# A change to a kernel

A Trainium2 kernel in raw Bass. Each change is traced through the code before it is run; then its result is given, and at the end why.

## The inputs

From the reference program:

~~~python
kernel_name = 'mk_dlrm_tower_d1_rec_r8_0c36bf'
~~~

The reference program's inputs, by name, type and shape:

~~~text
dense_ctx: float32 [2048, 16]
ids: int32 [2048, 16]
tbl_0: float32 [12500, 16]
tbl_1: float32 [1250, 16]
tbl_2: float32 [1000, 16]
tbl_3: float32 [1250, 16]
tbl_4: float32 [12500, 16]
tbl_5: float32 [125000, 16]
tbl_6: float32 [125000, 16]
tbl_7: float32 [125000, 16]
tbl_8: float32 [1250, 16]
tbl_9: float32 [1000, 16]
tbl_10: float32 [12500, 16]
tbl_11: float32 [1000, 16]
tbl_12: float32 [1250, 16]
tbl_13: float32 [12500, 16]
tbl_14: float32 [1250, 16]
tbl_15: float32 [1250, 16]
r_x0: float32 [2048, 39, 16]
W_top1: float32 [272, 512]
b_top1: float32 [512]
W_top2: float32 [512, 256]
b_top2: float32 [256]
W_top3: float32 [256, 1]
L0_rec_w: float32 [16, 16, 16]
L0_rec_alpha: float32 [624, 16]
L0_rec_hv: float32 [16, 16, 1]
~~~

## The kernel

This version passes the check below.

~~~python
from contextlib import ExitStack
import numpy as np
import concourse.bass as bass
from concourse import mybir
F32 = mybir.dt.float32
F32R = mybir.dt.float32r
F16 = mybir.dt.float16
BF16 = mybir.dt.bfloat16
I32 = mybir.dt.int32
U8 = mybir.dt.uint8
ALU = mybir.AluOpType
ACT = mybir.ActivationFunctionType
AX_X = mybir.AxisListType.X
P = 128
VOCAB = [12500, 1250, 1000, 1250, 12500, 125000, 125000, 125000, 1250, 1000, 12500, 1000, 1250, 12500, 1250, 1250]
B, F, H, D, K = 2048, 39, 16, 16, 16
S = len(VOCAB)
REP = F
FLAT = S * D
N1, N2, DC = 512, 256, 16
PARTS = 2
LOOKED_UP = [1, 3, 8, 12, 14, 15, 2, 9, 11]
GATHERED = [0, 4, 5, 6, 7, 10, 13]
NL, NG = len(LOOKED_UP), len(GATHERED)
LAST = NL - 1
OUTER = LOOKED_UP[:LAST]
REST = [n for n in range(NL) if VOCAB[LOOKED_UP[n]] > 8 * P]
REST_TILES = [REST[0:4], REST[4:6]]
STEPS = [0, 1, 2, 3, "rest0", 4, 5, "rest1", 6, 7, 8]
NSTEP = len(STEPS)
REST_AT = [STEPS.index("rest0"), STEPS.index("rest1")]
STEP_OF = [STEPS.index(n) for n in range(NL)]
TABLES_OF = [(0, 5), (5, 9)]
STEPS_OF = [(0, 6), (6, 11)]
LAST_STEP = STEP_OF[LAST]
BATCHES = [[(0, 3), (3, 2)], [(5, 2), (7, 2)]]
DISTANCES = [(0, n) for n, _ in BATCHES[1]] + [(q, n) for q in range(1, 4) for part in BATCHES for n, _ in part]
GB = 256
GROUPS = B // GB
TPG = GB // P
QB = 512
QUARTERS = B // QB
NDIG = NL * B // P
UNIT = 8 * GB
RING = 6
HH = 2
LU = -(-H // HH)
def first_f(i):
    return REP * i // FLAT
def last_f(i):
    return (REP * i + REP - 1) // FLAT
def pair_tables():
    outer = [(first_f(s * D + d), s * D + d) for s in OUTER for d in range(D)]
    inner = [(first_f(s * D + d), s * D + d) for s in GATHERED + [LOOKED_UP[LAST]] for d in range(D)]
    extra = [(last_f(i), i) for i in range(FLAT) if last_f(i) != first_f(i)]
    left = extra * HH
    left = left + [(-1, -1)] * (P - len(left))
    return outer, inner, left, len(extra)
PAIRS_O, PAIRS_G, PAIRS_L, NX = pair_tables()
LROWS = NX * HH
TILE_ORDER = [0, 2, 1]
LOADED = 80
def left_blocks():
    return sorted({(h // HH, h // 2) for h in range(H)})
LBLOCKS = left_blocks()
NLB = len(LBLOCKS)
def slots(f, i):
    t0 = max(REP * i, FLAT * f) - FLAT * f
    t1 = min(REP * i + REP, FLAT * f + FLAT) - FLAT * f
    n0, n1 = t0 // D, (t1 - 1) // D
    first = (n0, t0 - n0 * D, min(D, t1 - n0 * D))
    last = (n1, 0, t1 - n1 * D) if n1 > n0 else None
    return first, last, list(range(n0 + 1, n1))
def alpha_rows():
    rows = np.full((3, 4, P), F * S)
    ranges = np.zeros((D, 3, 3, P), np.float32)
    for t, pairs in enumerate((PAIRS_O, PAIRS_G, PAIRS_L)):
        for p, (f, i) in enumerate(pairs):
            if f < 0:
                continue
            first, last, whole = slots(f, i)
            rows[t, 0, p] = f * S + first[0]
            ranges[first[1]:first[2], t, 0, p] = 1
            if last:
                rows[t, 1, p] = f * S + last[0]
                ranges[last[1]:last[2], t, 1, p] = 1
            for w, n in enumerate(whole):
                rows[t, 2 + w, p] = f * S + n
            ranges[:, t, 2, p] = 1
    return rows, ranges
CONST = {}
def const_columns():
    at = 0
    for name, n in (("low", 1), ("minus_low", 1), ("high", 1), ("high_rest", 1), ("part", HH), ("b2", 2), ("w3", 2),
                    ("alpha", 3 * 4 * K), ("fold", 2 * 32), ("fold_rest", 4 * 32), ("fold_last", 32), ("spread_g", P),
                    ("spread_o", P), ("ident", P)):
        CONST[name] = slice(at, at + n)
        at += n
    return at
NCONST = const_columns()
NROWS = CONST["fold"].start
def shape_constants():
    c = np.zeros((P, NCONST), np.float32)
    p = np.arange(P)
    c[:, CONST["low"]] = p[:, None]
    c[:, CONST["minus_low"]] = -p[:, None]
    c[:, CONST["high"]] = p[:, None] // D
    c[:, CONST["high_rest"]] = 8 + p[:, None] % 32 // D
    hh = np.zeros((P, HH))
    hh[np.arange(LROWS), np.arange(LROWS) // NX] = 1
    c[:, CONST["part"]] = hh
    fold = np.zeros((P, 2, 32))
    rest = np.zeros((P, 4, 32))
    for t in range(2):
        fold[p, t, 16 * t + p % D] = 1
    for n, (tile, at) in {n: (tile, at) for tile, ns in enumerate(REST_TILES) for at, n in enumerate(ns)}.items():
        r = 32 * at + np.arange(32)
        rest[r, n // 2, 16 * (n % 2) + r % D] = 1
    c[:, CONST["fold"]] = fold.reshape(P, -1)
    c[:, CONST["fold_rest"]] = rest.reshape(P, -1)
    last = np.zeros((P, 32))
    last[p, D + p % D] = 1
    c[:, CONST["fold_last"]] = last
    for name, pairs in (("spread_g", PAIRS_G), ("spread_o", PAIRS_O)):
        m = np.zeros((P, P))
        where = {i: r for r, (_, i) in enumerate(pairs)}
        for r, (_, i) in enumerate(PAIRS_L):
            if i in where:
                m[where[i], r] = 1
        c[:, CONST[name]] = m
    c[:, CONST["ident"]] = np.eye(P)
    return c
def dlrm_tower(nc, ids_l, ids_g, small_tables, tables, x0_main, x0_left, dense_t, w_hv, ranges, w1z, w1d, w2, consts,
               low_d, high_d, y):
    with ExitStack() as ctx:
        def sb(name, shape, dt=F32):
            return ctx.enter_context(nc.sbuf_tensor(name, shape, dt))
        def sem(name):
            return ctx.enter_context(nc.semaphore(name))
        const = sb("const", [P, NCONST])
        warm = sb("warm", [P, 2])
        idl_sb = sb("idl_sb", [P, NDIG], I32)
        low_i = sb("low_i", [P, NDIG], I32)
        high_i = sb("high_i", [P, NDIG], I32)
        low_h = sb("low_h", [P, NDIG], U8)
        high_h = sb("high_h", [P, NDIG], U8)
        idg_sb = sb("idg_sb", [P, B // P, NG], I32)
        NT = NL * P
        parts = sb("parts", [P, PARTS, NT], F32R)
        rest_rows = sb("rest_rows", [P, len(REST) * 32])
        lows = sb("lows", [P, NL, QB], U8)
        highs = sb("highs", [P, NL, QB], U8)
        high_rest = sb("high_rest", [P, 2, QB], U8)
        distance = sb("distance", [P, 5, QB], F16)
        onehot = sb("onehot", [P, NL, QB], F32R)
        masked = sb("masked", [P, NSTEP - 1, QB])
        masked_last = sb("masked_last", [P, QB])
        e_all = sb("e_all", [P, B // P, NG * D])
        e_outer = sb("e_outer", [P, 2, QB])
        e_inner = sb("e_inner", [P, 2, GB])
        xm = sb("xm", [P, RING, 8, GB])
        xl = sb("xl", [P, 2, LU, GB])
        coef_o = sb("coef_o", [P, H, 32])
        coef_g = sb("coef_g", [P, H, 32])
        coef_l = sb("coef_l", [P, NLB, 32])
        wr_sb = sb("wr_sb", [D, K * H + K])
        range_sb = sb("range_sb", [D, 3 * 3 * P])
        wh_sb = sb("wh_sb", [D, K * H])
        term = sb("term", [P, 3, K * H])
        left_sb = sb("left_sb", [P, K, H])
        w1z_sb = sb("w1z_sb", [P, 2, N1])
        w1d_sb = sb("w1d_sb", [64, 2, P])
        dense_sb = sb("dense_sb", [64, B])
        w2_sb = sb("w2_sb", [P, N1 // P, N2])
        z_sb = sb("z_sb", [P, 2, GB])
        h1_sb = sb("h1_sb", [P, N1 // P, GB])
        h2_sb = sb("h2_sb", [P, N2 // P, GB])
        y_sb = sb("y_sb", [P, GROUPS, GB // 4])
        tab_f = xm[:, RING - 1, :, :].rearrange("p h b -> p (h b)")[:, 0:NT]
        def cc(name, *split):
            return const[:, CONST[name]]
        low_row, minus_low_row = cc("low"), cc("minus_low")
        high_row, rest_row = cc("high"), cc("high_rest")
        part_rows, ident = cc("part"), cc("ident")
        fold = cc("fold").rearrange("p (t c) -> p t c", t=2)
        fold_rest = cc("fold_rest").rearrange("p (t c) -> p t c", t=4)
        fold_last, spread_g, spread_o = cc("fold_last"), cc("spread_g"), cc("spread_o")
        b2_sb, w3_sb = cc("b2"), cc("w3")
        alpha_sb = cc("alpha").rearrange("p (t s k) -> p t s k", t=3, s=4)
        bank = [ctx.enter_context(nc.psum_tensor(f"bank{i}", [P, 512], F32)) for i in range(8)]
        look_ps = bank[0:2]
        outer_ps, inner_ps, left_ps, z_ps = bank[2:6]
        h1_ps = bank[6:8]
        h2_ps, y_ps = bank[6], bank[7]
        sum_ps = [(bank[2], bank[3]), (bank[4], bank[5]), (bank[6], bank[7])]
        idl_in = sem("idl_in")
        idg_in = sem("idg_in")
        table_in = [sem(f"table_in{j}") for j in range(3)]
        rest_rows_in = sem("rest_rows_in")
        rows_in = sem("rows_in")
        const_in = sem("const_in")
        weights_in = sem("weights_in")
        digits_ready = sem("digits_ready")
        lows_out = sem("lows_out")
        highs_out = sem("highs_out")
        lows_in = [sem(f"lows_in{i}") for i in range(2)]
        highs_in = [sem(f"highs_in{i}") for i in range(2)]
        rest_in = [sem(f"rest_in{i}") for i in range(2)]
        mlp_in = sem("mlp_in")
        xm_in = [sem(f"xm_in{i}") for i in range(RING)]
        xl_in = [sem(f"xl_in{i}") for i in range(2)]
        warm_ready = sem("warm_ready")
        ones_ready = sem("ones_ready")
        zeroed = sem("zeroed")
        first_part = sem("first_part")
        split_done = sem("split_done")
        wh_done = sem("wh_done")
        whole_added = sem("whole_added")
        summed = sem("summed")
        term_ready = sem("term_ready")
        coef_done = sem("coef_done")
        left_done = sem("left_done")
        coef_l_done = sem("coef_l_done")
        onehot_ready = [sem(f"onehot_ready{i}") for i in range(2)]
        distance_ready = sem("distance_ready")
        looked = sem("looked")
        masked_ready = sem("masked_ready")
        folded = sem("folded")
        outer_copied = sem("outer_copied")
        gathered = [sem(f"gathered{i}") for i in range(2)]
        transposed = sem("transposed")
        inner_copied = sem("inner_copied")
        left_spread = sem("left_spread")
        product_ready = sem("product_ready")
        left_ready = sem("left_ready")
        contracted = sem("contracted")
        left_contracted = sem("left_contracted")
        z_copied = sem("z_copied")
        h1_summed = sem("h1_summed")
        h1_ready = sem("h1_ready")
        h2_summed = sem("h2_summed")
        h2_ready = sem("h2_ready")
        y_summed = sem("y_summed")
        y_ready = sem("y_ready")
        stored = sem("stored")
        CHUNK = NT // 3
        def gathered_by(g):
            return 16 * TPG * NG * (g // 2 + 1)
        def main_unit(g, tile, a):
            return 4 * g + 2 * tile + a
        block = ctx.enter_context(nc.Block())
        @block.sync
        def _(sp):
            sp.dma_start(idl_sb[:, :], ids_l).then_inc(idl_in, 16)
            sp.dma_start(wr_sb[:, :], w_hv).then_inc(weights_in, 16)
            sp.dma_start(range_sb[:, :], ranges).then_inc(weights_in, 16)
            for j in range(3):
                sp.dma_start(tab_f[:, j * CHUNK:(j + 1) * CHUNK],
                             small_tables[:, j * CHUNK:(j + 1) * CHUNK]).then_inc(table_in[j], 16)
            sp.dma_start(const[:, 0:NROWS], consts[:, 0:NROWS]).then_inc(rows_in, 16)
            sp.dma_start(rest_rows[:, :], small_tables[:, NT:]).then_inc(rest_rows_in, 16)
            def load_lows(q, part):
                first, end = TABLES_OF[part]
                if q >= 1:
                    sp.wait_ge(onehot_ready[part], (end - first) * q)
                sp.dma_start(lows[:, first:end, :].rearrange("p n b -> p (n b)"),
                             low_d[q:q + 1, first * QB:end * QB].broadcast_to([P, (end - first) * QB])).then_inc(
                    lows_in[part], 16)
            def load_highs(q, part):
                first, end = TABLES_OF[part]
                if q >= 1:
                    sp.wait_ge(masked_ready, NSTEP * (q - 1) + STEPS_OF[part][1])
                sp.dma_start(highs[:, first:end, :].rearrange("p n b -> p (n b)"),
                             high_d[q:q + 1, first * QB:end * QB].broadcast_to([P, (end - first) * QB])).then_inc(
                    highs_in[part], 16)
                ns = REST_TILES[part]
                digits = high_d[q, :].rearrange("(n b) -> n b", n=NL)
                rows = digits[ns[0]:ns[-1] + 1:ns[1] - ns[0], :].unsqueeze(1).broadcast_to([len(ns), 32, QB])
                sp.dma_start(high_rest[0:32 * len(ns), part, :], rows).then_inc(rest_in[part], 16)
            def load_main(g, tile, a):
                u = main_unit(g, tile, a)
                if u >= RING:
                    sp.wait_ge(contracted, u - RING + 1)
                elif u == RING - 1:
                    sp.wait_ge(split_done, 3)
                sp.dma_start(xm[:, u % RING, :, :].rearrange("p h b -> p (h b)"), x0_main[g, tile, a]).then_inc(
                    xm_in[u % RING], 16)
            def load_left(g):
                if g >= 2:
                    sp.wait_ge(left_contracted, g - 1)
                sp.dma_start(xl[0:LOADED, g % 2, :, :].rearrange("p u b -> p (u b)"), x0_left[g]).then_inc(xl_in[g % 2], 16)
            sp.wait_ge(lows_out, 16)
            load_lows(0, 0)
            sp.wait_ge(highs_out, 16)
            load_highs(0, 0)
            load_lows(0, 1)
            load_highs(0, 1)
            sp.dma_start(const[:, NROWS:], consts[:, NROWS:]).then_inc(const_in, 16)
            for g in range(GROUPS):
                q = g // 2 + 1
                if 0 < g and q < QUARTERS:
                    load_lows(q, g % 2)
                load_main(g, 0, 0)
                load_main(g, 0, 1)
                if 0 < g and q < QUARTERS:
                    load_highs(q, g % 2)
                load_main(g, 1, 0)
                load_main(g, 1, 1)
                load_left(g)
                if g == 0:
                    load_lows(1, 0)
                    load_highs(1, 0)
            sp.wait_ge(y_ready, GROUPS)
            sp.dma_start(y.rearrange("(g q b) a -> q g (b a)", g=GROUPS, q=4), y_sb[0:97:32, :, :]).then_inc(stored, 16)
            sp.wait_ge(stored, 16)
        @block.gpsimd
        def _(pool):
            for coef in (coef_o, coef_g, coef_l):
                pool.memset(coef[:, :, :], 0.0).then_inc(zeroed, 1)
            pool.memset(masked[:, REST_AT[1], :], 0.0).then_inc(zeroed, 1)
            pool.memset(dense_sb[:, :], 1.0).then_inc(ones_ready, 1)
            pool.wait_ge(idg_in, 16)
            for g in range(GROUPS):
                if g >= 2:
                    pool.wait_ge(gathered[g % 2], gathered_by(g - 2))
                for t in range(g * TPG, (g + 1) * TPG):
                    for n, s in enumerate(GATHERED):
                        pool.indirect_dma_start(
                            out=e_all[:, t, n * D:(n + 1) * D], out_offset=None,
                            in_=tables[s], in_offset=bass.IndirectOffsetOnAxis(ap=idg_sb[:, t, n:n + 1], axis=0),
                        ).then_inc(gathered[g % 2], 16)
        @block.scalar
        def _(act):
            act.dma_start(idg_sb[:, :, :], ids_g).then_inc(idg_in, 16)
            act.wait_ge(warm_ready, 1)
            act.activation(warm[:, 1:2], warm[:, 0:1], ACT.Copy)
            act.wait_ge(digits_ready, 4)
            act.dma_start(low_d.rearrange("q (c j) -> (q c) j", j=NDIG), low_h[:, :]).then_inc(lows_out, 16)
            act.dma_start(high_d.rearrange("q (c j) -> (q c) j", j=NDIG), high_h[:, :]).then_inc(highs_out, 16)
            for j in range(3):
                cols = slice(j * CHUNK, (j + 1) * CHUNK)
                act.wait_ge(table_in[j], 16)
                act.activation(parts[:, 0, cols], tab_f[:, cols], ACT.Copy).then_inc(first_part, 1)
            def make_onehots(q, part):
                start, end = TABLES_OF[part]
                made = DISTANCES.index((q, start))
                act.wait_ge(lows_in[part], 16 * (q + 1))
                if made > 0:
                    act.wait_ge(onehot_ready[1 - part], (TABLES_OF[1 - part][1] - TABLES_OF[1 - part][0]) * (q + part))
                for first, count in BATCHES[part]:
                    act.activation(distance[:, first - start:first - start + count, :], lows[:, first:first + count, :],
                                   ACT.Abs, bias=minus_low_row).then_inc(distance_ready, 1)
                for i, (first, count) in enumerate(BATCHES[part]):
                    if q > 0:
                        act.wait_ge(looked, NSTEP * (q - 1) + max(STEP_OF[first + count - 1], REST_AT[1]) + 1)
                    act.wait_ge(distance_ready, made + i + 1)
                    act.activation(onehot[:, first:first + count, :], distance[:, first - start:first - start + count, :],
                                   ACT.Relu, scale=-1.0, bias=1.0).then_inc(onehot_ready[part], count)
            def spread_coef_l():
                act.wait_ge(left_done, 1)
                act.wait_ge(zeroed, 4)
                for h in range(H):
                    n = LBLOCKS.index((h // HH, h // 2))
                    last = act.activation(coef_l[0:LROWS, n, h % 2 * K:(h % 2 + 1) * K], left_sb[0:LROWS, :, h],
                                          ACT.Copy, scale=part_rows[0:LROWS, h % HH:h % HH + 1])
                last.then_inc(coef_l_done, 1)
            def copy_outer(q):
                act.wait_ge(folded, q + 1)
                if q >= 2:
                    act.wait_ge(left_spread, 2 * (q - 1))
                act.activation(e_outer[:, q % 2, :], outer_ps[:, :], ACT.Copy).then_inc(outer_copied, 1)
            def copy_inner(g):
                act.wait_ge(transposed, g + 1)
                if g >= 2:
                    act.wait_ge(left_spread, g - 1)
                act.activation(e_inner[:, g % 2, :], inner_ps[:, g % 2 * GB:(g % 2 + 1) * GB], ACT.Copy).then_inc(inner_copied, 1)
            def copy_z(g):
                act.wait_ge(left_contracted, g + 1)
                if g >= 1:
                    act.wait_ge(h1_summed, 2 * g)
                act.activation(z_sb[:, :, :], z_ps[:, :].rearrange("p (a b) -> p a b", a=2), ACT.Copy).then_inc(z_copied, 1)
            def relu1(m, i):
                act.wait_ge(h1_summed, 2 * m + (i + 1))
                if m >= 1:
                    act.wait_ge(h2_summed, m)
                act.activation(h1_sb[:, 2 * i:2 * i + 2, :],
                               h1_ps[i][:, :].rearrange("p (a b) -> p a b", a=2), ACT.Relu).then_inc(h1_ready, 1)
            def relu2(m):
                act.wait_ge(h2_summed, m + 1)
                if m >= 1:
                    act.wait_ge(y_summed, m)
                for a in range(2):
                    act.activation(h2_sb[:, a, :], h2_ps[:, a * GB:(a + 1) * GB], ACT.Relu,
                                   bias=b2_sb[:, a:a + 1]).then_inc(h2_ready, 1)
            def copy_y(m):
                act.wait_ge(y_summed, m + 1)
                act.activation(y_sb[:, m, :], y_ps[:, 0:GB // 4], ACT.Copy).then_inc(y_ready, 1)
            act.wait_ge(rows_in, 16)
            make_onehots(0, 1)
            spread_coef_l()
            act.wait_ge(ones_ready, 1)
            for i in range(2):
                act.dma_start(dense_sb[32 * i:32 * i + 16, :], dense_t).then_inc(mlp_in, 16)
            act.dma_start(w1d_sb[:, :, :], w1d.rearrange("p (a n) -> p a n", a=2)).then_inc(mlp_in, 16)
            act.dma_start(w1z_sb[:, :, :], w1z.rearrange("(a p) n -> p a n", p=P)).then_inc(mlp_in, 16)
            act.dma_start(w2_sb[:, :, :], w2.rearrange("(a p) n -> p a n", p=P)).then_inc(mlp_in, 16)
            copy_outer(0)
            make_onehots(1, 0)
            for g in range(GROUPS):
                copy_inner(g)
                if g > 0:
                    relu1(g - 1, 0)
                    relu1(g - 1, 1)
                q = (g + 1) // 2 + 1
                if q < QUARTERS:
                    make_onehots(q, (g + 1) % 2)
                if g % 2 == 1 and g < GROUPS - 1:
                    copy_outer(g // 2 + 1)
                if g > 0:
                    relu2(g - 1)
                copy_z(g)
                if g > 0:
                    copy_y(g - 1)
            m = GROUPS - 1
            relu1(m, 0)
            relu1(m, 1)
            relu2(m)
            copy_y(m)
        @block.vector
        def _(dve):
            dve.memset(warm[:, 0:1], 0.0).then_inc(warm_ready, 1)
            dve.wait_ge(idl_in, 16)
            dve.tensor_scalar(low_i[:, :], idl_sb[:, :], P - 1, None, ALU.bitwise_and).then_inc(digits_ready, 1)
            dve.tensor_scalar(high_i[:, :], idl_sb[:, :], 7, None, ALU.logical_shift_right).then_inc(digits_ready, 1)
            dve.wait_ge(digits_ready, 2)
            dve.tensor_copy(low_h[:, :], low_i[:, :]).then_inc(digits_ready, 1)
            dve.tensor_copy(high_h[:, :], high_i[:, :]).then_inc(digits_ready, 1)
            def rest_of(j):
                cols = slice(j * CHUNK, (j + 1) * CHUNK)
                dve.wait_ge(first_part, j + 1)
                dve.tensor_tensor(parts[:, 1, cols], tab_f[:, cols], parts[:, 0, cols], ALU.subtract).then_inc(split_done, 1)
            def multiply_weights():
                dve.wait_ge(weights_in, 32)
                dve.tensor_tensor(wh_sb[:, :].rearrange("p (k h) -> p k h", k=K),
                                  wr_sb[:, 0:K * H].rearrange("p (k h) -> p k h", k=K),
                                  wr_sb[:, K * H:].unsqueeze(2).broadcast_to([D, K, H]), ALU.mult).then_inc(wh_done, 1)
            def add_whole():
                dve.wait_ge(rows_in, 16)
                dve.tensor_tensor(alpha_sb[:, :, 2, :], alpha_sb[:, :, 2, :], alpha_sb[:, :, 3, :],
                                  ALU.add).then_inc(whole_added, 1)
            def make_coef(i):
                t = TILE_ORDER[i]
                if i == 0:
                    dve.wait_ge(whole_added, 1)
                    dve.wait_ge(zeroed, 4)
                dve.wait_ge(summed, i + 1)
                if i == 1:
                    dve.wait_ge(coef_done, 2)
                if i == 2:
                    dve.wait_ge(left_done, 1)
                one, two = sum_ps[i]
                dve.tensor_tensor(term[:, 0:2, :].rearrange("p s (k h) -> p s k h", k=K),
                                  one[:, :].rearrange("p (s k h) -> p s k h", s=2, k=K),
                                  alpha_sb[:, t, 0:2, :].unsqueeze(3).broadcast_to([P, 2, K, H]),
                                  ALU.mult).then_inc(term_ready, 1)
                dve.tensor_tensor(term[:, 2, :].rearrange("p (k h) -> p k h", k=K),
                                  two[:, 0:K * H].rearrange("p (k h) -> p k h", k=K),
                                  alpha_sb[:, t, 2, :].unsqueeze(2).broadcast_to([P, K, H]),
                                  ALU.mult).then_inc(term_ready, 1)
                dve.wait_ge(term_ready, 2 * i + 2)
                if t < 2:
                    coef = (coef_o, coef_g)[t]
                    terms = term[:, :, :].rearrange("p s (k m r) -> p r m k s", k=K, r=2)
                    for r in range(2):
                        dve.tensor_reduce(coef[:, r::2, r * K:(r + 1) * K], terms[:, r], AX_X, ALU.add).then_inc(coef_done, 1)
                else:
                    dve.tensor_reduce(left_sb[:, :, :], term[:, :, :].rearrange("p s (k h) -> p k h s", k=K), AX_X,
                                      ALU.add).then_inc(left_done, 1)
            def make_onehot(n):
                if n == 0:
                    dve.wait_ge(lows_in[0], 16)
                dve.tensor_scalar(onehot[:, n, :], lows[:, n, :], low_row, None, ALU.is_equal).then_inc(onehot_ready[0], 1)
            def take_rows(q, j):
                what = STEPS[j]
                dve.wait_ge(looked, NSTEP * q + j + 1)
                if j == 0 and q >= 1:
                    dve.wait_ge(folded, q)
                for part in range(2):
                    if j == STEPS_OF[part][0]:
                        dve.wait_ge(highs_in[part], 16 * (q + 1))
                ps = look_ps[(NSTEP * q + j) % 2]
                if what == LAST:
                    out, digits, rows, n = masked_last[:, :], highs[:, LAST, :], high_row, P
                elif what in ("rest0", "rest1"):
                    tile = REST_AT.index(j)
                    dve.wait_ge(rest_in[tile], 16 * (q + 1))
                    out, digits, rows, n = masked[:, j, :], high_rest[:, tile, :], rest_row, 32 * len(REST_TILES[tile])
                else:
                    out, digits, rows, n = masked[:, j, :], highs[:, what, :], high_row, P
                dve.scalar_tensor_tensor(out[0:n], digits[0:n], rows[0:n], ps[0:n, :], ALU.is_equal,
                                         ALU.mult).then_inc(masked_ready, 1)
            def multiply(g, tile, a):
                u = main_unit(g, tile, a)
                dve.wait_ge(xm_in[u % RING], 16 * (u // RING + 1))
                if tile == 0:
                    dve.wait_ge(outer_copied, g // 2 + 1)
                    value = outer_ps[:, g % 2 * GB:(g % 2 + 1) * GB]
                else:
                    dve.wait_ge(inner_copied, g + 1)
                    value = inner_ps[:, g % 2 * GB:(g % 2 + 1) * GB]
                x = xm[:, u % RING, :, :]
                dve.tensor_tensor(x, x, value.unsqueeze(1).broadcast_to([P, 8, GB]), ALU.mult).then_inc(product_ready, 1)
            def multiply_left(g):
                dve.wait_ge(xl_in[g % 2], 16 * (g // 2 + 1))
                dve.wait_ge(left_spread, g + 1)
                x = xl[0:LROWS, g % 2, :, :]
                dve.tensor_tensor(x, x, left_ps[0:LROWS, 0:GB].unsqueeze(1).broadcast_to([LROWS, LU, GB]),
                                  ALU.mult).then_inc(left_ready, 1)
            multiply_weights()
            rest_of(0)
            rest_of(1)
            add_whole()
            rest_of(2)
            make_coef(0)
            make_coef(1)
            make_onehot(0)
            make_onehot(1)
            for n in range(2, TABLES_OF[0][1]):
                make_onehot(n)
                take_rows(0, n - 2)
            for j in range(3, NSTEP):
                take_rows(0, j)
            make_coef(2)
            multiply(0, 0, 0)
            multiply(0, 0, 1)
            multiply(0, 1, 0)
            multiply(0, 1, 1)
            take_rows(1, 0)
            take_rows(1, 1)
            multiply_left(0)
            for j in range(2, 6):
                take_rows(1, j)
            multiply(1, 0, 0)
            multiply(1, 0, 1)
            for g in range(1, GROUPS):
                q = g // 2 + 1
                first, end = STEPS_OF[g % 2]
                more = q < QUARTERS
                multiply(g, 1, 0)
                if more:
                    take_rows(q, first)
                    take_rows(q, first + 1)
                multiply(g, 1, 1)
                if more:
                    take_rows(q, first + 2)
                    take_rows(q, first + 3)
                    if g % 2 == 1:
                        take_rows(q, first + 4)
                multiply_left(g)
                if more and g % 2 == 0:
                    take_rows(q, first + 4)
                    take_rows(q, first + 5)
                if g < GROUPS - 1:
                    multiply(g + 1, 0, 0)
                    multiply(g + 1, 0, 1)
        @block.tensor
        def _(pe):
            def sum_weights(i):
                t = TILE_ORDER[i]
                if i == 0:
                    pe.wait_ge(wh_done, 1)
                one, two = sum_ps[i]
                for s in range(3):
                    out = (one[:, 0:K * H], one[:, K * H:2 * K * H], two[:, 0:K * H])[s]
                    last = pe.matmul(out, range_sb[:, (3 * t + s) * P:(3 * t + s + 1) * P], wh_sb[:, :],
                                     start=(s != 1), stop=True, skip_group_check=True)
                last.then_inc(summed, 1)
            def look_up(q, j):
                what, at = STEPS[j], NSTEP * q + j
                if at >= 2:
                    pe.wait_ge(masked_ready, at - 1)
                ps = look_ps[at % 2]
                if what in ("rest0", "rest1"):
                    part = REST_AT.index(j)
                    ns = REST_TILES[part]
                    pe.wait_ge(onehot_ready[part], (TABLES_OF[part][1] - TABLES_OF[part][0]) * q + max(ns) + 1 - TABLES_OF[part][0])
                    for i, n in enumerate(ns):
                        first = 32 * REST.index(n)
                        last = pe.matmul(ps[32 * i:32 * i + 32, :], rest_rows[:, first:first + 32],
                                         onehot[:, n, :].bitcast(F32), start=True, stop=True, skip_group_check=True)
                else:
                    part = 0 if what < TABLES_OF[0][1] else 1
                    pe.wait_ge(onehot_ready[part], (TABLES_OF[part][1] - TABLES_OF[part][0]) * q + what + 1 - TABLES_OF[part][0])
                    for c in range(PARTS):
                        last = pe.matmul(ps[:, :], parts[:, c, what * P:(what + 1) * P], onehot[:, what, :],
                                         start=(c == 0), stop=(c == PARTS - 1))
                last.then_inc(looked, 1)
            def fold_outer(q):
                pe.wait_ge(masked_ready, NSTEP * q + NSTEP)
                if q >= 1:
                    pe.wait_ge(product_ready, main_unit(2 * q - 1, 1, 1) + 1)
                for t in range(2):
                    for c in range(4):
                        pe.matmul(outer_ps[32 * c:32 * c + 32, :], fold[:, t, :], masked[:, STEP_OF[2 * c + t], :],
                                  start=(t == 0), stop=(t == 1 and c == 3), skip_group_check=True)
                for c in range(3):
                    pe.matmul(outer_ps[32 * c:32 * c + 32, :], fold_rest[:, c, :], masked[:, REST_AT[c // 2], :],
                              start=False, stop=True, skip_group_check=True)
                last = pe.matmul(inner_ps[96:128, :], fold_last, masked_last[:, :], start=True, stop=True, skip_group_check=True)
                last.then_inc(folded, 1)
            def place_inner(g):
                pe.wait_ge(gathered[g % 2], gathered_by(g))
                for t in range(TPG):
                    first = g % 2 * GB + t * P
                    last = pe.matmul(inner_ps[0:NG * D, first:first + P], e_all[:, g * TPG + t, :], ident,
                                     start=True, stop=True, is_transpose=True, skip_group_check=True)
                last.then_inc(transposed, 1)
            def spread_left(g):
                pe.wait_ge(inner_copied, g + 1)
                if g >= 1:
                    pe.wait_ge(left_ready, g)
                else:
                    pe.wait_ge(left_done, 1)
                pe.matmul(left_ps[0:LROWS, 0:GB], spread_o[:, 0:LROWS], e_outer[:, g // 2 % 2, g % 2 * GB:(g % 2 + 1) * GB],
                          start=True, stop=False)
                pe.matmul(left_ps[0:LROWS, 0:GB], spread_g[:, 0:LROWS], e_inner[:, g % 2, :],
                          start=False, stop=True).then_inc(left_spread, 1)
            def contract(g, tile, a):
                u = main_unit(g, tile, a)
                if u == 2:
                    pe.wait_ge(coef_done, 4)
                pe.wait_ge(product_ready, u + 1)
                coef = (coef_o, coef_g)[tile]
                for r in range(2):
                    for c in range(4):
                        last = pe.matmul(z_ps[32 * c:32 * c + 32, a * GB:(a + 1) * GB], coef[:, 8 * a + 2 * c + r, :],
                                         xm[:, u % RING, 2 * c + r, :], start=(tile == 0 and a == 0 and r == 0), stop=False,
                                         skip_group_check=True)
                last.then_inc(contracted, 1)
            def contract_left(g):
                if g == 0:
                    pe.wait_ge(coef_l_done, 1)
                pe.wait_ge(left_ready, g + 1)
                for n, (u, m) in enumerate(LBLOCKS):
                    last = pe.matmul(z_ps[32 * (m % 4):32 * (m % 4) + 32, m // 4 * GB:(m // 4 + 1) * GB],
                                     coef_l[0:LROWS, n, :], xl[0:LROWS, g % 2, u, :], start=False, stop=True,
                                     skip_group_check=True)
                last.then_inc(left_contracted, 1)
            def layer1(m):
                if m >= 1:
                    pe.wait_ge(y_ready, m)
                else:
                    pe.wait_ge(mlp_in, 80)
                for a in range(2):
                    for i in range(2):
                        pe.matmul(h1_ps[i][:, a * GB:(a + 1) * GB], w1d_sb[32 * i:32 * i + 17, a, :],
                                  dense_sb[32 * i:32 * i + 17, m * GB:(m + 1) * GB], start=(a == 0), stop=False,
                                  skip_group_check=True)
                pe.wait_ge(z_copied, m + 1)
                for i in range(2):
                    for a in range(2):
                        for k in range(2):
                            cols = slice((2 * i + a) * P, (2 * i + a + 1) * P)
                            last = pe.matmul(h1_ps[i][:, a * GB:(a + 1) * GB], w1z_sb[:, k, cols], z_sb[:, k, :],
                                             start=False, stop=(k == 1), skip_group_check=True)
                    last.then_inc(h1_summed, 1)
            def layer2(m):
                pe.wait_ge(h1_ready, 2 * m + 2)
                for a in range(2):
                    for c in range(N1 // P):
                        last = pe.matmul(h2_ps[:, a * GB:(a + 1) * GB], w2_sb[:, c, a * P:(a + 1) * P], h1_sb[:, c, :],
                                         start=(a == 0 and c == 0), stop=(c == N1 // P - 1), skip_group_check=True)
                last.then_inc(h2_summed, 1)
            def layer3(m):
                pe.wait_ge(h2_ready, 2 * m + 2)
                for a in range(2):
                    for q in range(4):
                        last = pe.matmul(y_ps[32 * q:32 * q + 1, 0:GB // 4], w3_sb[:, a:a + 1],
                                         h2_sb[:, a, q * (GB // 4):(q + 1) * (GB // 4)], start=(a == 0), stop=(a == 1))
                last.then_inc(y_summed, 1)
            for t in range(3):
                sum_weights(t)
            pe.wait_ge(split_done, 3)
            pe.wait_ge(rest_rows_in, 16)
            for j in range(NSTEP):
                look_up(0, j)
            pe.wait_ge(zeroed, 4)
            pe.wait_ge(rows_in, 16)
            pe.wait_ge(const_in, 16)
            pe.wait_ge(coef_done, 2)
            fold_outer(0)
            place_inner(0)
            spread_left(0)
            contract(0, 0, 0)
            contract(0, 0, 1)
            look_up(1, 0)
            look_up(1, 1)
            contract(0, 1, 0)
            contract(0, 1, 1)
            look_up(1, 2)
            look_up(1, 3)
            contract_left(0)
            look_up(1, 4)
            look_up(1, 5)
            for g in range(1, GROUPS):
                q = g // 2 + 1
                first, end = STEPS_OF[g % 2]
                more = q < QUARTERS
                place_inner(g)
                if more:
                    look_up(q, first)
                    look_up(q, first + 1)
                layer1(g - 1)
                if more:
                    look_up(q, first + 2)
                    look_up(q, first + 3)
                spread_left(g)
                if more and g % 2 == 1:
                    look_up(q, first + 4)
                contract(g, 0, 0)
                contract(g, 0, 1)
                if more and g % 2 == 0:
                    look_up(q, first + 4)
                    look_up(q, first + 5)
                elif more:
                    fold_outer(q)
                contract(g, 1, 0)
                layer2(g - 1)
                contract(g, 1, 1)
                contract_left(g)
                layer3(g - 1)
            m = GROUPS - 1
            layer1(m)
            layer2(m)
            layer3(m)
def kernel(dense_ctx, ids, r_x0, W_top1, b_top1, W_top2, b_top2, W_top3, L0_rec_w, L0_rec_alpha, L0_rec_hv, **tables):
    import numpy as _np
    import concourse.bacc as _bacc
    from concourse import mybir as _mybir
    from concourse.bass_utils import run_bass_kernel_spmd as _run
    flat = lambda a: _np.ascontiguousarray(_np.asarray(a))
    ids, w1, hv = flat(ids), flat(W_top1), flat(L0_rec_hv)
    rows_to = lambda a, n: _np.concatenate([a, _np.zeros((n - a.shape[0],) + a.shape[1:], a.dtype)], 0)
    x0 = flat(r_x0).transpose(1, 2, 0)
    x0 = _np.concatenate([x0, _np.zeros((1, H, B), x0.dtype)], 0)
    x0 = _np.concatenate([x0, _np.zeros((F + 1, LU * HH - H, B), x0.dtype)], 1).reshape(F + 1, LU * HH, GROUPS, GB)
    main = x0[_np.array([[f for f, _ in PAIRS_O], [f for f, _ in PAIRS_G]])][:, :, 0:H]
    main = main.reshape(2, P, 2, 8, GROUPS, GB).transpose(4, 0, 2, 1, 3, 5)
    row = _np.arange(LOADED)
    part = _np.minimum(row // NX, HH - 1)
    left = x0[_np.array([f for f, _ in PAIRS_L[:LOADED]])].reshape(LOADED, LU, HH, GROUPS, GB)[row, :, part]
    small = [rows_to(flat(tables[f"tbl_{s}"]), 10 * P).reshape(10, P, D).transpose(1, 0, 2) for s in LOOKED_UP]
    small = [t[:, 0:8].reshape(P, P) for t in small] + [small[n][:, 8:10].reshape(P, 2 * D) for n in REST]
    rows, ranges = alpha_rows()
    alpha = rows_to(flat(L0_rec_alpha), F * S + 1)
    consts = shape_constants()
    consts[:, CONST["alpha"]] = alpha[rows].transpose(2, 0, 1, 3).reshape(P, -1)
    consts[:, CONST["b2"]] = flat(b_top2).reshape(2, P).T
    consts[:, CONST["w3"]] = flat(W_top3).reshape(2, P).T
    w1d = rows_to(_np.concatenate([w1[K * H:], flat(b_top1)[None]], 0), 32)
    arrays = {
        "ids_l": flat(ids[:, LOOKED_UP].reshape(QUARTERS, QB, NL).transpose(0, 2, 1)).reshape(P, NDIG),
        "ids_g": flat(ids[:, GATHERED].reshape(B // P, P, NG).transpose(1, 0, 2)),
        **{f"tbl_{s}": flat(tables[f"tbl_{s}"]) for s in GATHERED},
        "small_tables": _np.concatenate(small, 1),
        "x0_main": flat(main).reshape(GROUPS, 2, 2, P, UNIT),
        "x0_left": flat(left.transpose(2, 0, 1, 3)).reshape(GROUPS, LOADED, LU * GB),
        "dense_t": flat(flat(dense_ctx).T),
        "w_hv": _np.concatenate([flat(L0_rec_w).transpose(2, 0, 1).reshape(D, K * H), hv[:, :, 0].T], 1),
        "ranges": ranges.reshape(D, 3 * 3 * P),
        "w1z": flat(w1[:K * H].reshape(K, H, N1).transpose(1, 0, 2).reshape(K * H, N1)),
        "w1d": _np.concatenate([w1d[:, 0:2 * P], w1d[:, 2 * P:4 * P]], 0),
        "w2": flat(W_top2),
        "consts": consts,
    }
    nc = _bacc.Bacc("TRN2", target_bir_lowering=False, num_devices=1)
    aps = {n: nc.dram_tensor(n, a.shape, _mybir.dt.from_np(a.dtype), kind="ExternalInput").ap() for n, a in arrays.items()}
    table_aps = {s: aps.pop(f"tbl_{s}") for s in GATHERED}
    low_d = nc.dram_tensor("low_d", (QUARTERS, NL * QB), U8, kind="Internal").ap()
    high_d = nc.dram_tensor("high_d", (QUARTERS, NL * QB), U8, kind="Internal").ap()
    y = nc.dram_tensor("y", (B, 1), _mybir.dt.float32, kind="ExternalOutput").ap()
    dlrm_tower(nc, tables=table_aps, low_d=low_d, high_d=high_d, y=y, **aps)
    return _run(nc, [arrays], core_ids=[0]).results[0]["y"]
~~~

## The check

Each version is built for the chip and then run in the instruction-level simulator with its race detector on. The run must end, and the outputs must be finite and agree with the reference within bounds. A version can fail by a data race, a semaphore race, a deadlock, NaN or inf, wrong values, a read of memory that it has not written, or a refusal by the build. The simulator fills memory that was never written with NaN and refuses most reads of bytes that still belong to an earlier tile. The race detector takes semaphore waits and drains, with what follows from them, as order. Queue order serves between TensorE's matmuls and transposes, except in the row-tile case below; on another engine it does not order a compute instruction's write after an earlier compute instruction's read, whatever the distance. It also counts as data races, when nothing orders them, two engines on one PSUM bank and 32-partition quadrant, reads included; two matmuls from different row tiles of one tiling mode into one bank and quadrant; and two Pool instructions in which different Q7 cores both read or both write the same 16 partitions, the cores being counted from each operand's start partition. A wait on an engine's compute instruction covers its earlier compute instructions. Most reads of SBUF or PSUM bytes last written under another tensor's name are refused, padding included.

## Change 1, to the kernel above

~~~diff
--- before.py
+++ after.py
@@ -169,13 +169,15 @@
         term = sb("term", [P, 3, K * H])
         left_sb = sb("left_sb", [P, K, H])
         w1z_sb = sb("w1z_sb", [P, 2, N1])
-        w1d_sb = sb("w1d_sb", [64, 2, P])
-        dense_sb = sb("dense_sb", [64, B])
+        w1d_raw = sb("w1d_raw", [P, N1])
+        w1d_sb = sb("w1d_sb", [P, N1], F32R)
+        dense_sb = sb("dense_sb", [P, B], F32R)
         w2_sb = sb("w2_sb", [P, N1 // P, N2])
         z_sb = sb("z_sb", [P, 2, GB])
         h1_sb = sb("h1_sb", [P, N1 // P, GB])
         h2_sb = sb("h2_sb", [P, N2 // P, GB])
         y_sb = sb("y_sb", [P, GROUPS, GB // 4])
+        dense_raw = xl[:, 1, :, :].rearrange("p u b -> p (u b)")
         tab_f = xm[:, RING - 1, :, :].rearrange("p h b -> p (h b)")[:, 0:NT]
         def cc(name, *split):
             return const[:, CONST[name]]
@@ -207,6 +209,9 @@
         highs_in = [sem(f"highs_in{i}") for i in range(2)]
         rest_in = [sem(f"rest_in{i}") for i in range(2)]
         mlp_in = sem("mlp_in")
+        dense_in = sem("dense_in")
+        dense_high = sem("dense_high")
+        dense_split = sem("dense_split")
         xm_in = [sem(f"xm_in{i}") for i in range(RING)]
         xl_in = [sem(f"xl_in{i}") for i in range(2)]
         warm_ready = sem("warm_ready")
@@ -288,6 +293,8 @@
             def load_left(g):
                 if g >= 2:
                     sp.wait_ge(left_contracted, g - 1)
+                if g == 1:
+                    sp.wait_ge(dense_split, 3)
                 sp.dma_start(xl[0:LOADED, g % 2, :, :].rearrange("p u b -> p (u b)"), x0_left[g]).then_inc(xl_in[g % 2], 16)
             sp.wait_ge(lows_out, 16)
             load_lows(0, 0)
@@ -318,7 +325,16 @@
             for coef in (coef_o, coef_g, coef_l):
                 pool.memset(coef[:, :, :], 0.0).then_inc(zeroed, 1)
             pool.memset(masked[:, REST_AT[1], :], 0.0).then_inc(zeroed, 1)
-            pool.memset(dense_sb[:, :], 1.0).then_inc(ones_ready, 1)
+            pool.memset(dense_raw, 1.0).then_inc(ones_ready, 1)
+            def split_dense():
+                pool.wait_ge(dense_in, 80)
+                pool.tensor_copy(w1d_sb[:, :], w1d_raw[:, :]).then_inc(dense_high, 1)
+                pool.tensor_copy(dense_sb[:, :], dense_raw).then_inc(dense_high, 1)
+                pool.wait_ge(dense_high, 2)
+                for i in (1, 3):
+                    rows = slice(32 * i, 32 * i + 32)
+                    pool.tensor_tensor(w1d_sb[rows, :], w1d_raw[rows, :], w1d_sb[rows, :], ALU.subtract).then_inc(dense_split, 1)
+                pool.tensor_tensor(dense_sb[64:P, :], dense_raw[64:P, :], dense_sb[64:P, :], ALU.subtract).then_inc(dense_split, 1)
             pool.wait_ge(idg_in, 16)
             for g in range(GROUPS):
                 if g >= 2:
@@ -329,6 +345,8 @@
                             out=e_all[:, t, n * D:(n + 1) * D], out_offset=None,
                             in_=tables[s], in_offset=bass.IndirectOffsetOnAxis(ap=idg_sb[:, t, n:n + 1], axis=0),
                         ).then_inc(gathered[g % 2], 16)
+                if g == 1:
+                    split_dense()
         @block.scalar
         def _(act):
             act.dma_start(idg_sb[:, :, :], ids_g).then_inc(idg_in, 16)
@@ -399,9 +417,9 @@
             make_onehots(0, 1)
             spread_coef_l()
             act.wait_ge(ones_ready, 1)
-            for i in range(2):
-                act.dma_start(dense_sb[32 * i:32 * i + 16, :], dense_t).then_inc(mlp_in, 16)
-            act.dma_start(w1d_sb[:, :, :], w1d.rearrange("p (a n) -> p a n", a=2)).then_inc(mlp_in, 16)
+            for i in range(4):
+                act.dma_start(dense_raw[32 * i:32 * i + 16, :], dense_t).then_inc(dense_in, 16)
+            act.dma_start(w1d_raw[:, :], w1d).then_inc(dense_in, 16)
             act.dma_start(w1z_sb[:, :, :], w1z.rearrange("(a p) n -> p a n", p=P)).then_inc(mlp_in, 16)
             act.dma_start(w2_sb[:, :, :], w2.rearrange("(a p) n -> p a n", p=P)).then_inc(mlp_in, 16)
             copy_outer(0)
@@ -650,12 +668,13 @@
                 if m >= 1:
                     pe.wait_ge(y_ready, m)
                 else:
-                    pe.wait_ge(mlp_in, 80)
+                    pe.wait_ge(mlp_in, 32)
+                    pe.wait_ge(dense_split, 3)
                 for a in range(2):
                     for i in range(2):
-                        pe.matmul(h1_ps[i][:, a * GB:(a + 1) * GB], w1d_sb[32 * i:32 * i + 17, a, :],
-                                  dense_sb[32 * i:32 * i + 17, m * GB:(m + 1) * GB], start=(a == 0), stop=False,
-                                  skip_group_check=True)
+                        cols = slice((2 * i + a) * P, (2 * i + a + 1) * P)
+                        pe.matmul(h1_ps[i][:, a * GB:(a + 1) * GB], w1d_sb[:, cols], dense_sb[:, m * GB:(m + 1) * GB],
+                                  start=(a == 0), stop=False, skip_group_check=True)
                 pe.wait_ge(z_copied, m + 1)
                 for i in range(2):
                     for a in range(2):
@@ -769,7 +788,7 @@
         "w_hv": _np.concatenate([flat(L0_rec_w).transpose(2, 0, 1).reshape(D, K * H), hv[:, :, 0].T], 1),
         "ranges": ranges.reshape(D, 3 * 3 * P),
         "w1z": flat(w1[:K * H].reshape(K, H, N1).transpose(1, 0, 2).reshape(K * H, N1)),
-        "w1d": _np.concatenate([w1d[:, 0:2 * P], w1d[:, 2 * P:4 * P]], 0),
+        "w1d": _np.concatenate([w1d] * 4, 0),
         "w2": flat(W_top2),
         "consts": consts,
     }
~~~

### Trace

1. The hunks, in order.
- Buffers: `w1d_raw` is new at [128,512] F32. `w1d_sb` becomes [128,512] F32R and `dense_sb` [128,2048] F32R. `dense_raw` is a view of `xl[:, 1]`.
- Semaphores: `dense_in`, `dense_high` and `dense_split` are new.
- `load_left(1)` on SP waits for `dense_split` 3.
- Pool: the memset moves to `dense_raw`; `split_dense` runs after the gathers of g=1 and holds two copies and three subtractions.
- ScalarE queue: four dense DMAs and one weight DMA increment `dense_in`. `mlp_in` keeps two DMAs.
- TensorE `layer1`: one K=128 F32R matmul per (a, i) replaces the K=17 one; its waits become `mlp_in` 32 and `dense_split` 3.
- Host: `w1d` becomes four copies of the 32-row block.

2. Space. `w1d_raw` adds 2048 bytes per partition and `w1d_sb` adds 1024, while `dense_sb` keeps 8192. Is 3072 bytes too much? The largest items are xm 49152, masked 20480, onehot 18432, xl 16384, parts 9216 and dense 8192. The whole list comes to about 194.4 KB before the change and 197.5 KB after it. The Trainium skill gives about 208 KiB usable, 212992 bytes, so more than 15 KB remain.

3. Shapes. `xl[:, 1, :, :]` has LU * GB = 8*256 = 2048 columns, equal to B. `dense_raw[32 * i:32 * i + 16, :]` for i=0..3 covers rows 0-15, 32-47, 64-79 and 96-111, each [16,2048], matching `dense_t`. Host `[w1d] * 4` gives [128,512], matching `w1d_raw`. The shapes agree.

4. Values. Block 0 of `w1d_sb` is high, block 1 low, block 2 high, block 3 low. Dense blocks 0 and 1 are high, 2 and 3 low. The contraction over 128 rows therefore sums high*high, low*high, high*low and low*low. Row 16 of each block is the bias against 1.0; the low part of 1.0 is 0. Rows 17-31 carry zero weights, and dense there is the memset 1.0 or its low part 0, so nothing uninitialised enters. Columns `(2 * i + a) * P` match those of the `w1z_sb` matmuls. The product is right.

5. PSUM flags in `layer1`. Matmul a=0 has start and clears the bank's bits; a=1 writes columns 256-511 with bits clear and overwrites; the z matmuls then add. This is one row tile, K=128, so no row-tile conflict arises in banks 6 and 7.

6. Does `dense_raw` collide with xl traffic? Its first writer is the Pool memset with `ones_ready`; ScalarE's `act.wait_ge(ones_ready, 1)` stands before the four DMAs; Pool's `pool.wait_ge(dense_in, 80)` takes all 5*16. `load_left(1)` is the first xl DMA into slot 1 and waits for all three `dense_split` increments, the last of which follows every `dense_raw` read. `multiply_left(1)` reads rows under `xl_in[1]` 16. Slot 0 is untouched. Closed.

7. Can the new waits form a cycle? SP stalls at `load_left(1)` until Pool splits. Pool has by then issued the gathers of g=0 and g=1 without a slot wait, and needs ScalarE's DMAs. ScalarE reaches them after `make_onehots(0, 1)` and `spread_coef_l()`, which needs `left_done` from `make_coef(1)`. That needs loads SP issued before g=0. SP's earlier wait at u=7 is `contracted` 2, reached by TensorE before `layer1(0)`. No link returns to `load_left(1)`, so no deadlock.

8. Are the removed waits replaced? `mlp_in` now gets w1z and w2 only, 32 in all. `dense_split` 3 covers Pool's earlier copies, including block 0 of both tensors. `layer1(0)` is therefore ordered after every write it reads.

9. Operand legality. Pool touches only SBUF. The subtractions start at partitions 32, 96 and 64, and out equals in1 element for element. F32R outputs from an F32 source have a parallel in ScalarE's writes of `parts`; whether Pool's copy rounds likewise, the Trainium skill does not say.

10. Pool's own instructions. The two copies start at partition 0, so core k serves partitions 16k..16k+15 in both. In the subtraction at 32, core 0 serves 32-47, which core 2 wrote in the copy. Is that ordered? `pool.wait_ge(dense_high, 2)` lies between, so yes.

11. The three subtractions have no wait between them. For i=1, core 0 takes 32-47 and core 1 takes 48-63. For i=3, core 0 takes 96-111 and core 1 takes 112-127. These two share no partitions.

12. The last subtraction is `dense_sb[64:P, :]`, counted from 64: core 0 takes 64-79, core 1 80-95, core 2 96-111, core 3 112-127. Against i=3, partitions 96-111 are read and written by core 0 in one and core 2 in the other; 112-127 by core 1 and core 3. The Trainium skill states that consecutive Pool instructions are no barrier between Q7 cores.

13. Does it matter that the bytes differ, `w1d_sb` against `dense_sb`? The check names "the same 16 partitions", and counts reads against reads, where no data could be damaged, so its terms are partitions rather than bytes. Nothing between the two instructions waits on `dense_split` on Pool. The pair is unordered under that rule. Only a byte-wise reading would let it through.

14. After the split, Pool issues only gathers, so no further core mapping changes follow. Before it, all memsets start at 0.

15. Weighing. Values, space, waits and the reuse of xl close. The remaining fault is the pair `w1d_sb[96:128]` and `dense_sb[64:128]` on Pool, with different cores on the same partitions and no wait. It would appear on every schedule. The forecast is a data race, with some doubt over whether the detector demands shared bytes.

Verdict before the run: it fails with a data race (chance of passing: 33 in 100).

### Result

The version failed with a data race.

~~~text
RaceCondition: Serialization hazard (Pool instruction with Q7 core 2 reading SBUF partitions 32-47 then Pool instruction with Q7 core 0 reading SBUF partitions 32-47): the earlier instruction completes at semaphore $149 >= 224 and engine Pool has only waited for $149 >= 0 when the current instruction issues; two Q7 cores both reading, or both writing, the same 16 SBUF partitions at the same time can corrupt data and hang the Pool engine (seen on trn2 hardware). Make the Pool engine wait for the earlier instruction's completion before it issues the current one.
Earlier instruction:
I-225 :  PL DMACopy out=[dt.float32@e_all_set+208:[[1792, 128], [1, 16]]] in=[dt.float32@tbl_13_set:[[16, 12500], [1, 16]], dt.int32@idg_sb_set+13:[[112, 128], [1, 1]], R[Pool_last_index_223]] queue=qPoolDynamic mode=Copy oob_is_err=True cce_op=AluOpType.bypass single_packet=False ant_dge_precooked=False  update:S[gathered0]+=16
Current instruction:
I-272 :  PL TensorTensor wait:S[dense_high]>=2 out=[dt.float32r@w1d_sb_set+16384:[[512, 32], [1, 512]]] in=[dt.float32@w1d_raw_set+16384:[[512, 32], [1, 512]], dt.float32r@w1d_sb_set+16384:[[512, 32], [1, 512]]] op=AluOpType.subtract  update:S[dense_split]++1
~~~

## Trying a fix

The message pairs I-225, a Pool gather whose index read of `idg_sb` puts Q7 core 2 on partitions 32-47, with I-272, the `w1d_sb` subtraction starting at 32, where core 0 reads them. I-225 is the last gather of g=0: 16 * 2 * 7 = 224 on `gathered[0]`. `if g == 1: split_dense()` sets this off, since `dense_high` 2 covers the copies but not the gathers' completion. Both `gathered` semaphores must reach 224 before the first subtraction. The same slip stands twice more: between the subtraction at 96 and `dense_sb[64:P, :]` (step 12), and between the subtractions and the gathers of g=2, counted from partition 0. `dense_split` 2 and 3 must be awaited there. Starting every subtraction at 0 would also overwrite the high blocks, so waits are the cure.

~~~diff
--- before.py
+++ after.py
@@ -332,8 +332,12 @@
                 pool.tensor_copy(dense_sb[:, :], dense_raw).then_inc(dense_high, 1)
                 pool.wait_ge(dense_high, 2)
+                for done in gathered:
+                    pool.wait_ge(done, gathered_by(1))
                 for i in (1, 3):
                     rows = slice(32 * i, 32 * i + 32)
                     pool.tensor_tensor(w1d_sb[rows, :], w1d_raw[rows, :], w1d_sb[rows, :], ALU.subtract).then_inc(dense_split, 1)
+                pool.wait_ge(dense_split, 2)
                 pool.tensor_tensor(dense_sb[64:P, :], dense_raw[64:P, :], dense_sb[64:P, :], ALU.subtract).then_inc(dense_split, 1)
+                pool.wait_ge(dense_split, 3)
             pool.wait_ge(idg_in, 16)
             for g in range(GROUPS):
~~~

All 28 gathers of g=0 and g=1 are complete before core numbering shifts, the shifted subtractions that share partitions are separated, and g=2 gathers start after the third. The subtractions at 32 and 96 share no partitions. Each added wait rests on Pool work already issued, so no cycle arises; later `gathered` increments follow the waits. Space is unchanged. What remains is a hidden fault in the F32R path or its rounding on Pool, which seems unlikely. Chance of passing: 87 in 100.

The patched version passed the check.

The pass confirms that the added waits, two on the `gathered` semaphores and two on `dense_split`, together clear the one reported hazard and leave none that the check reports; none was tested alone, and the patched version was not run on a chip. The patch cures the fault and keeps the whole change. It gives up the overlap of the subtractions with the gathers of g=0 and g=1, and that of the last subtraction with the gathers of g=2.

## Why change 1 failed

The rule comes from the check and the message: different Q7 cores that both read the same 16 partitions count, whatever the bytes; `idg_sb` and `w1d_raw` share none. A gather's index read counts as such a read, and it completes on its own `gathered` semaphore.

In the passing kernel the gathers stood beside Pool memsets only, all starting at partition 0, so no mapping shifted. The hazard is real on trn2: the message cites hardware corruption and a hung Pool engine.

The trace in hindsight. The forecast of a data race was right, but by another pair than the reported one. Step 12's pair, the i=3 and `dense_sb[64:P, :]` subtractions, comes after the reported instruction. That it would be reported too is likely but not run; the patched version orders it with `pool.wait_ge(dense_split, 2)`.

Step 14, "no further core mapping changes follow", is false: the last subtraction starts at 64, while the following gathers read `idg_sb` from 0. Step 15, "The remaining fault is the pair", is false: a gather with the first subtraction is met first. Step 10 tested the start-32 subtraction against the copies and left out the gathers.

Step 13's doubt is settled: partitions count, not bytes, and reads against reads. Its aside that reads against reads are a case "where no data could be damaged" is false: by the message, two cores both reading the same partitions can corrupt data and hang the Pool engine.

To carry over. When a Pool compute instruction is added whose operands start at another partition than those of the Pool instructions around it, compare its core-to-partition map with theirs, indirect DMA index reads included. Where different cores both read or both write the same 16 partitions, look for a wait or an explicit drain between the two that covers the completion of the earlier one; for a gather a wait on its own DMA semaphore does.
